# A change to a kernel

A Trainium2 kernel in Tile for eight cores. Each change is traced through the code before it is run; then its result is given, and at the end why.

## The reference

~~~python
import numpy as np
import jax
import jax.numpy as jnp
def _softmax(x, axis=-1):
    return jax.nn.softmax(x, axis=axis)
def _gelu(x):
    return jax.nn.gelu(x, approximate=True)
def _silu(x):
    return jax.nn.silu(x)
def _sigmoid(x):
    return jax.nn.sigmoid(x)
def _layernorm(x, axis=-1, eps=1e-05):
    m = jnp.mean(x, axis=axis, keepdims=True)
    v = jnp.var(x, axis=axis, keepdims=True)
    return (x - m) / jnp.sqrt(v + eps)
def _scatter_add(tgt, idx, src, axis=0):
    return tgt.at[idx].add(src)
def _segment_sum(src, seg, n):
    return jax.ops.segment_sum(src, seg, n)
kernel_name = 'mk_rec_standalone_d1_rec_r8_7e6605'
def setup_float32(seed: int=0):
    np.random.seed(seed)
    _w = jnp.asarray
    def _rec_inputs():
        import jax
        import jax.numpy as jnp
        _rk = jax.random.key(0)
        r_emb_inputs = 7.22013e-05 + 1.00017 * jax.random.normal(jax.random.fold_in(_rk, 1), (2048, 16, 256), jnp.float32)
        return r_emb_inputs
    r_emb_inputs = _rec_inputs()
    def _L0_rec_setup():
        import jax, jax.numpy as jnp
        import numpy as np
        NUM_FIELDS = 16
        EMBED = 256
        BATCH = 256
        NUM_PAIRS = NUM_FIELDS * (NUM_FIELDS - 1) // 2
        key = jax.random.key(0)
        k1, k2, k3 = jax.random.split(key, 3)
        emb_inputs = jax.random.normal(k1, (BATCH, NUM_FIELDS, EMBED), dtype=jnp.float32)
        bound = 1.0 / np.sqrt(NUM_PAIRS)
        weight = jax.random.uniform(k2, (NUM_PAIRS, EMBED, EMBED), dtype=jnp.float32, minval=-bound, maxval=bound)
        bias = jax.random.uniform(k3, (NUM_PAIRS, EMBED), dtype=jnp.float32, minval=-bound, maxval=bound)
        return {'emb_inputs': emb_inputs, 'weight': weight, 'bias': bias}
    _L0_rec_all = _L0_rec_setup()
    _L0_rec_in = {k: v for k, v in _L0_rec_all.items() if k in ('weight', 'bias')}
    del _L0_rec_all
    return {'r_emb_inputs': r_emb_inputs, 'L0_rec_weight': _L0_rec_in['weight'], 'L0_rec_bias': _L0_rec_in['bias']}
def reference_float32(r_emb_inputs, L0_rec_weight, L0_rec_bias):
    import jax
    import jax.numpy as jnp
    def _L0_rec_ref(emb_inputs, weight, bias):
        import jax, jax.numpy as jnp
        import numpy as np
        NUM_FIELDS = 16
        EMBED = 256
        BATCH = 256
        NUM_PAIRS = NUM_FIELDS * (NUM_FIELDS - 1) // 2
        row_idx, col_idx = np.triu_indices(NUM_FIELDS, k=1)
        p = emb_inputs[:, row_idx]
        q = emb_inputs[:, col_idx]
        out = jnp.einsum('bpe,pef->bpf', p, weight) * q + bias
        return out
    y = _L0_rec_ref(r_emb_inputs, L0_rec_weight, L0_rec_bias)
    return y
_drawn_inputs = setup_float32
def setup_float32(seed=0):
    import zlib
    import numpy as np
    out = dict(_drawn_inputs(seed))
    spreads = {}
    factors = {}
    for name, (base, spread) in spreads.items():
        noise = np.random.default_rng([zlib.crc32(name.encode()), seed]).standard_normal(out[name].shape)
        drawn = base * np.exp(spread * noise) if base else spread * noise
        out[name] = jnp.asarray(drawn.astype(out[name].dtype))
    for name, factor in factors.items():
        out[name] = (out[name] * factor).astype(out[name].dtype)
    return out
def setup_inputs():
    return {k: jnp.asarray(v).astype(jnp.bfloat16) for k, v in setup_float32(0).items()}
def reference(**inputs):
    out = reference_float32(**{k: v.astype(jnp.float32) for k, v in inputs.items()})
    return jax.tree.map(lambda v: v.astype(jnp.bfloat16), out)
~~~

## The kernel

This version passes the check below.

~~~python
import numpy as np
import concourse.bass as bass
from concourse import mybir
from concourse.libnrt import (
    PhysicalAddress,
    get_dma_mask_from_physical,
    logical_to_physical_core_id,
)
from concourse.masks import make_identity
F, E, P = 16, 256, 128
PAIRS = [(i, j) for i in range(F) for j in range(i + 1, F)]
NP = len(PAIRS)
CH = 8
NCH = NP // CH
BT = 2
BF = mybir.dt.bfloat16
F32 = mybir.dt.float32
MUL, ADD = mybir.AluOpType.mult, mybir.AluOpType.add
NARM = 256
def input_shard_spec():
    return {"r_emb_inputs": (("core_a", "core_b", "hbm"), None, None)}
def segments(p0, n):
    out = []
    for p in range(p0, p0 + n, 2):
        (i0, j0), (i1, j1) = PAIRS[p], PAIRS[p + 1]
        out.append((p, [(0, 2, i0, j0)] if i0 == i1 else [(0, 1, i0, j0), (1, 1, i1, j1)]))
    return out
def kernel(tc, ins, outs):
    nc = tc.nc
    x, w, bias = ins["r_emb_inputs"], ins["L0_rec_weight"], ins["L0_rec_bias"]
    out = outs[0]
    POOL, SP = mybir.EngineType.Pool, mybir.EngineType.SP
    with (
        tc.sbuf_pool(name="const", bufs=1) as const,
        tc.sbuf_pool(name="wts", bufs=1) as wpool,
        tc.sbuf_pool(name="res", bufs=3) as rpool,
        tc.sbuf_pool(name="tmp", bufs=4) as tpool,
        tc.psum_pool(name="ps", bufs=4) as ps,
        tc.psum_pool(name="psb", bufs=2) as psb,
        tc.psum_pool(name="pst", bufs=2) as pst,
    ):
        ident = const.tile([P, P], BF, name="ident")
        make_identity(nc, ident[:])
        bias_sb = const.tile([NP, E], BF, name="bias_sb")
        xs = const.tile([P, BT, F, E], BF, name="xs")
        xT = const.tile([P, F - 1, 2, BT * P], BF, name="xT")
        slots = [const.tile([P, BT, CH, E], BF, name=f"slot{p}") for p in range(1, 8)]
        for b in range(BT):
            nc.sync.dma_start(out=xs[:, b], in_=x[b * P : (b + 1) * P])
        nc.scalar.dma_start(out=bias_sb[:], in_=bias[:, :])
        wt = [wpool.tile([P, CH, 2, E], BF, name=f"wt{k}") for k in range(4)]
        def load_w(c):
            nc.scalar.dma_start(
                out=wt[c % 4][:],
                in_=w[c * CH : (c + 1) * CH].rearrange("n (p k) f -> p n k f", k=2),
            )
        done_T = set()
        def transpose_field(i):
            if i in done_T:
                return
            done_T.add(i)
            pt = pst.tile([P, 2, BT * P], BF, name="pt")
            for b in range(BT):
                xv = xs[:, b, i].rearrange("p (e k) -> p k e", k=2)
                for k in range(2):
                    nc.tensor.transpose(pt[:, k, b * P : (b + 1) * P], xv[:, k], ident[:])
            nc.scalar.copy(xT[:, i], pt[:])
        with tc.collective(
            replica_groups=[list(range(8))],
            shared_outs=[s[:] for s in slots],
            sems=8,
        ) as cc:
            rsem, credit = cc.sems[:7], cc.sems[7]
            for c in range(NCH):
                load_w(c)
                res = rpool.tile([P, BT, CH, E], BF, name="res")
                for p, segs in segments(c * CH, CH):
                    for _, _, i, _ in segs:
                        transpose_field(i)
                    r = p - c * CH
                    bp = psb.tile([P, 2, E], F32, name="bp")
                    for h in range(2):
                        nc.tensor.matmul(
                            bp[:, h],
                            lhsT=ident[:NP, p + h : p + h + 1].broadcast_to([NP, P]),
                            rhs=bias_sb[:],
                            start=True,
                            stop=True,
                        )
                    bb = tpool.tile([P, 2, E], BF, name="bb")
                    nc.scalar.copy(bb[:], bp[:])
                    for b in range(BT):
                        acc = ps.tile([P, 2, E], F32, name="acc")
                        for o, n, i, j in segs:
                            for k in range(2):
                                nc.tensor.matmul(
                                    acc[:, o : o + n],
                                    lhsT=xT[:, i, k, b * P : (b + 1) * P],
                                    rhs=wt[c % 4][:, r + o : r + o + n, k],
                                    start=k == 0,
                                    stop=k == 1,
                                )
                        t = tpool.tile([P, 2, E], BF, name="t")
                        for o, n, i, j in segs:
                            nc.vector.tensor_tensor(
                                t[:, o : o + n], acc[:, o : o + n], xs[:, b, j : j + n], MUL
                            )
                        nc.vector.tensor_tensor(res[:, b, r : r + 2], t[:], bb[:], ADD)
                for arm in tc.SwitchCoreId([POOL, SP], n=NARM):
                    lg = arm.logical
                    rank, first = lg % 8, lg - lg % 8
                    def target(r):
                        me = arm.pa.phys
                        dst = logical_to_physical_core_id(first + r, arm.node_id_4, trn_type="TRN2")
                        pa = PhysicalAddress.from_phys(dst)
                        return pa, get_dma_mask_from_physical(me, dst)
                    if rank == 0:
                        for r in range(8):
                            src = res if r == 0 else slots[r - 1]
                            if r:
                                cc.wait_inc(rsem[r - 1], 16 if r < 4 else 8, acquire=[src[:]])
                            for b in range(BT):
                                row = r * BT * P + b * P
                                nc.sync.dma_start(
                                    out=out[row : row + P, c * CH : (c + 1) * CH, :],
                                    in_=src[:, b],
                                )
                        if c + 1 < NCH:
                            for r in range(1, 8):
                                pa, mask = target(r)
                                cc.remote_sem_update(
                                    credit,
                                    pid=pa.pnc,
                                    routing_id=pa.rid,
                                    dma_engine_mask=mask & -mask,
                                    release=[slots[r - 1][:]],
                                )
                    else:
                        pa, mask = target(0)
                        if c:
                            cc.wait_inc(
                                credit, 1, acquire_for_writing=[slots[rank - 1][:]], block_collective=True
                            )
                        cc.remote_dma(
                            slots[rank - 1][:].rearrange("p b n e -> p (b n e)"),
                            res[:].rearrange("p b n e -> p (b n e)"),
                            remote_sem=rsem[rank - 1],
                            pid=pa.pnc,
                            routing_id=pa.rid,
                            dma_engine_mask=mask,
                        )
~~~

## The check

Each version is built for the chip and then run in the instruction-level simulator with its race detector on. The run must end, and the outputs must be finite and agree with the reference within bounds. A version can fail by a data race, a semaphore race, a deadlock, NaN or inf, wrong values, a read of memory that it has not written, or a refusal by the build. The simulator fills memory that was never written with NaN and refuses most reads of bytes that still belong to an earlier tile. Tile gives a tile its slot at its first write; tiles of one tag take their slots in the order in which the code first writes them, while other ready work may be reordered; a deadlock over slots is found when the kernel is built.

## Change 1, to the kernel above

~~~diff
--- before.py
+++ after.py
@@ -1,4 +1,3 @@
-import numpy as np
 import concourse.bass as bass
 from concourse import mybir
 from concourse.libnrt import (
@@ -10,13 +9,17 @@
 F, E, P = 16, 256, 128
 PAIRS = [(i, j) for i in range(F) for j in range(i + 1, F)]
 NP = len(PAIRS)
+BT = 2
 CH = 8
-NCH = NP // CH
-BT = 2
+ROUNDS = [(0, 2), (2, 6)] + [(p, CH) for p in range(8, NP, CH)]
+NR = len(ROUNDS)
+NW = 4
 BF = mybir.dt.bfloat16
 F32 = mybir.dt.float32
 MUL, ADD = mybir.AluOpType.mult, mybir.AluOpType.add
 NARM = 256
+FEEDER = {0: 2, 1: 3}
+FED = {2: 0, 3: 1}
 def input_shard_spec():
     return {"r_emb_inputs": (("core_a", "core_b", "hbm"), None, None)}
 def segments(p0, n):
@@ -25,6 +28,10 @@
         (i0, j0), (i1, j1) = PAIRS[p], PAIRS[p + 1]
         out.append((p, [(0, 2, i0, j0)] if i0 == i1 else [(0, 1, i0, j0), (1, 1, i1, j1)]))
     return out
+def part(tile, n):
+    return tile[:, : BT * n * E]
+def blocks(ap):
+    return ap.rearrange("p (b n e) -> p b n e", b=BT, e=E)
 def kernel(tc, ins, outs):
     nc = tc.nc
     x, w, bias = ins["r_emb_inputs"], ins["L0_rec_weight"], ins["L0_rec_bias"]
@@ -32,28 +39,35 @@
     POOL, SP = mybir.EngineType.Pool, mybir.EngineType.SP
     with (
         tc.sbuf_pool(name="const", bufs=1) as const,
-        tc.sbuf_pool(name="wts", bufs=1) as wpool,
         tc.sbuf_pool(name="res", bufs=3) as rpool,
         tc.sbuf_pool(name="tmp", bufs=4) as tpool,
         tc.psum_pool(name="ps", bufs=4) as ps,
         tc.psum_pool(name="psb", bufs=2) as psb,
         tc.psum_pool(name="pst", bufs=2) as pst,
     ):
-        ident = const.tile([P, P], BF, name="ident")
-        make_identity(nc, ident[:])
         bias_sb = const.tile([NP, E], BF, name="bias_sb")
         xs = const.tile([P, BT, F, E], BF, name="xs")
         xT = const.tile([P, F - 1, 2, BT * P], BF, name="xT")
-        slots = [const.tile([P, BT, CH, E], BF, name=f"slot{p}") for p in range(1, 8)]
-        for b in range(BT):
-            nc.sync.dma_start(out=xs[:, b], in_=x[b * P : (b + 1) * P])
+        heads = [const.tile([P, BT * ROUNDS[0][1] * E], BF, name=f"head{p}") for p in range(1, 8)]
+        slots = [const.tile([P, BT * CH * E], BF, name=f"slot{p}") for p in range(1, 8)]
+        wt = [const.tile([P, CH * 2 * E], BF, name=f"wt{k}") for k in range(NW)]
+        wv = [t[:].rearrange("p (n k f) -> p n k f", k=2, f=E) for t in wt]
+        ident = const.tile([P, P], BF, name="ident")
+        xv = x.rearrange("(b p) f e -> p b f e", p=P)
+        def load_x(eng, f0, f1):
+            eng.dma_start(out=xs[:, :, f0:f1], in_=xv[:, :, f0:f1])
+        def load_w(eng, slot, p0, n, at=0):
+            eng.dma_start(
+                out=wv[slot][:, at : at + n],
+                in_=w[p0 : p0 + n].rearrange("n (p k) f -> p n k f", k=2),
+            )
+        load_x(nc.sync, 0, 3)
+        load_w(nc.scalar, 0, 0, 2)
         nc.scalar.dma_start(out=bias_sb[:], in_=bias[:, :])
-        wt = [wpool.tile([P, CH, 2, E], BF, name=f"wt{k}") for k in range(4)]
-        def load_w(c):
-            nc.scalar.dma_start(
-                out=wt[c % 4][:],
-                in_=w[c * CH : (c + 1) * CH].rearrange("n (p k) f -> p n k f", k=2),
-            )
+        load_x(nc.sync, 3, 9)
+        load_w(nc.scalar, 0, 2, 6, at=2)
+        load_x(nc.sync, 9, F)
+        make_identity(nc, ident[:])
         done_T = set()
         def transpose_field(i):
             if i in done_T:
@@ -61,91 +75,109 @@
             done_T.add(i)
             pt = pst.tile([P, 2, BT * P], BF, name="pt")
             for b in range(BT):
-                xv = xs[:, b, i].rearrange("p (e k) -> p k e", k=2)
+                v = xs[:, b, i].rearrange("p (e k) -> p k e", k=2)
                 for k in range(2):
-                    nc.tensor.transpose(pt[:, k, b * P : (b + 1) * P], xv[:, k], ident[:])
+                    nc.tensor.transpose(pt[:, k, b * P : (b + 1) * P], v[:, k], ident[:])
             nc.scalar.copy(xT[:, i], pt[:])
+        def compute(p0, n, res):
+            ws, w0 = (0, p0) if p0 < CH else ((p0 // CH) % NW, 0)
+            for p, segs in segments(p0, n):
+                for _, _, i, _ in segs:
+                    transpose_field(i)
+                r = p - p0
+                bp = psb.tile([P, 2, E], F32, name="bp")
+                for h in range(2):
+                    nc.tensor.matmul(
+                        bp[:, h],
+                        lhsT=ident[:NP, p + h : p + h + 1].broadcast_to([NP, P]),
+                        rhs=bias_sb[:],
+                        start=True,
+                        stop=True,
+                    )
+                bb = tpool.tile([P, 2, E], BF, name="bb")
+                nc.scalar.copy(bb[:], bp[:])
+                for b in range(BT):
+                    acc = ps.tile([P, 2, E], F32, name="acc")
+                    for o, m, i, j in segs:
+                        for k in range(2):
+                            nc.tensor.matmul(
+                                acc[:, o : o + m],
+                                lhsT=xT[:, i, k, b * P : (b + 1) * P],
+                                rhs=wv[ws][:, w0 + r + o : w0 + r + o + m, k],
+                                start=k == 0,
+                                stop=k == 1,
+                            )
+                    t = tpool.tile([P, 2, E], BF, name="t")
+                    for o, m, i, j in segs:
+                        nc.vector.tensor_tensor(
+                            t[:, o : o + m], acc[:, o : o + m], xs[:, b, j : j + m], MUL
+                        )
+                    nc.vector.tensor_tensor(res[:, b, r : r + 2], t[:], bb[:], ADD)
         with tc.collective(
             replica_groups=[list(range(8))],
-            shared_outs=[s[:] for s in slots],
-            sems=8,
+            shared_outs=[s[:] for s in heads + slots + wt],
+            sems=7 + 7 + NW + 2,
         ) as cc:
-            rsem, credit = cc.sems[:7], cc.sems[7]
-            for c in range(NCH):
-                load_w(c)
-                res = rpool.tile([P, BT, CH, E], BF, name="res")
-                for p, segs in segments(c * CH, CH):
-                    for _, _, i, _ in segs:
-                        transpose_field(i)
-                    r = p - c * CH
-                    bp = psb.tile([P, 2, E], F32, name="bp")
-                    for h in range(2):
-                        nc.tensor.matmul(
-                            bp[:, h],
-                            lhsT=ident[:NP, p + h : p + h + 1].broadcast_to([NP, P]),
-                            rhs=bias_sb[:],
-                            start=True,
-                            stop=True,
-                        )
-                    bb = tpool.tile([P, 2, E], BF, name="bb")
-                    nc.scalar.copy(bb[:], bp[:])
-                    for b in range(BT):
-                        acc = ps.tile([P, 2, E], F32, name="acc")
-                        for o, n, i, j in segs:
-                            for k in range(2):
-                                nc.tensor.matmul(
-                                    acc[:, o : o + n],
-                                    lhsT=xT[:, i, k, b * P : (b + 1) * P],
-                                    rhs=wt[c % 4][:, r + o : r + o + n, k],
-                                    start=k == 0,
-                                    stop=k == 1,
-                                )
-                        t = tpool.tile([P, 2, E], BF, name="t")
-                        for o, n, i, j in segs:
-                            nc.vector.tensor_tensor(
-                                t[:, o : o + n], acc[:, o : o + n], xs[:, b, j : j + n], MUL
-                            )
-                        nc.vector.tensor_tensor(res[:, b, r : r + 2], t[:], bb[:], ADD)
+            hsem, rsem, wsem = cc.sems[:7], cc.sems[7:14], cc.sems[14 : 14 + NW]
+            credit, wcredit = cc.sems[14 + NW :]
+            for c, (p0, n) in enumerate(ROUNDS):
+                res = rpool.tile([P, BT * CH * E], BF, name="res")
+                compute(p0, n, blocks(part(res, n)))
+                land, lsem = (heads, hsem) if c == 0 else (slots, rsem)
                 for arm in tc.SwitchCoreId([POOL, SP], n=NARM):
                     lg = arm.logical
                     rank, first = lg % 8, lg - lg % 8
                     def target(r):
-                        me = arm.pa.phys
                         dst = logical_to_physical_core_id(first + r, arm.node_id_4, trn_type="TRN2")
                         pa = PhysicalAddress.from_phys(dst)
-                        return pa, get_dma_mask_from_physical(me, dst)
+                        return pa, get_dma_mask_from_physical(arm.pa.phys, dst)
+                    def send(r, dst, src, sem):
+                        pa, mask = target(r)
+                        cc.remote_dma(
+                            dst, src, remote_sem=sem, pid=pa.pnc, routing_id=pa.rid, dma_engine_mask=mask
+                        )
+                    def signal(r, sem, release):
+                        pa, mask = target(r)
+                        cc.remote_sem_update(
+                            sem, pid=pa.pnc, routing_id=pa.rid, dma_engine_mask=mask & -mask, release=release
+                        )
+                    if rank not in FEEDER:
+                        for k in [1, 2, 3] if c == 0 else [c + 3]:
+                            if k * CH < NP:
+                                load_w(nc.sync, k % NW, k * CH, CH)
                     if rank == 0:
                         for r in range(8):
-                            src = res if r == 0 else slots[r - 1]
+                            src = part(res if r == 0 else land[r - 1], n)
                             if r:
-                                cc.wait_inc(rsem[r - 1], 16 if r < 4 else 8, acquire=[src[:]])
-                            for b in range(BT):
-                                row = r * BT * P + b * P
-                                nc.sync.dma_start(
-                                    out=out[row : row + P, c * CH : (c + 1) * CH, :],
-                                    in_=src[:, b],
-                                )
-                        if c + 1 < NCH:
-                            for r in range(1, 8):
-                                pa, mask = target(r)
-                                cc.remote_sem_update(
-                                    credit,
-                                    pid=pa.pnc,
-                                    routing_id=pa.rid,
-                                    dma_engine_mask=mask & -mask,
-                                    release=[slots[r - 1][:]],
-                                )
-                    else:
-                        pa, mask = target(0)
-                        if c:
-                            cc.wait_inc(
-                                credit, 1, acquire_for_writing=[slots[rank - 1][:]], block_collective=True
+                                cc.wait_inc(lsem[r - 1], 16 if r < 4 else 8, acquire=[src])
+                            row = r * BT * P
+                            nc.sync.dma_start(
+                                out=out[row : row + BT * P, p0 : p0 + n, :].rearrange(
+                                    "(b p) n e -> p b n e", p=P
+                                ),
+                                in_=blocks(src),
                             )
-                        cc.remote_dma(
-                            slots[rank - 1][:].rearrange("p b n e -> p (b n e)"),
-                            res[:].rearrange("p b n e -> p (b n e)"),
-                            remote_sem=rsem[rank - 1],
-                            pid=pa.pnc,
-                            routing_id=pa.rid,
-                            dma_engine_mask=mask,
+                    elif c >= 2:
+                        cc.wait_inc(
+                            credit, 1, acquire_for_writing=[slots[rank - 1][:]], block_collective=True
                         )
+                    if rank:
+                        send(0, part(land[rank - 1], n), part(res, n), lsem[rank - 1])
+                    for k in [1, 2] if c == 0 else [c + 2]:
+                        if k * CH >= NP:
+                            continue
+                        if rank in FED:
+                            if rank == 3 and k >= NW:
+                                cc.wait_inc(wcredit, 1, acquire_for_writing=[wt[k % NW][:]], block_collective=True)
+                            send(FED[rank], wt[k % NW][:], wt[k % NW][:], wsem[k % NW])
+                        if rank in FEEDER:
+                            cc.wait_inc(wsem[k % NW], 16, acquire=[wt[k % NW][:]])
+                    done_k = c - 1
+                    if rank == 0 and c >= 1 and c + 1 < NR:
+                        for r in range(1, 8):
+                            rel = [slots[r - 1][:]]
+                            if r == 2:
+                                rel.append(wt[done_k % NW][:])
+                            signal(r, credit, rel)
+                    if rank == 1 and c >= 1 and (done_k + NW) * CH < NP:
+                        signal(3, wcredit, [wt[done_k % NW][:]])
~~~

### Trace

1. Diff, in order.
   - `import numpy` goes. `ROUNDS` replaces equal chunks: (0,2), (2,6), (8,8) … (112,8), so NR = 16. `FEEDER` and `FED` pair 2→0 and 3→1.
   - `part` and `blocks` give flat slices and a 4-D view.
   - `wt` moves to `const`, flat, viewed by `wv`. `heads` (7 tiles) are new, and `slots` become flat.
   - x arrives in three field ranges, and weights of pairs 0–7 in two loads. `make_identity` comes later.
   - `compute` holds the old arithmetic, with `ws, w0`.
   - `shared_outs` gains `heads` and `wt`. The semaphores are 7 `hsem`, 7 `rsem`, 4 `wsem`, `credit` and `wcredit`, 20 in all.
   - The arms gain weight loads for ranks 2–7, weight sends 2→0 and 3→1, `wsem` waits, and `wcredit`. `credit` starts at c = 2.

2. Space per partition, in bytes: bias 512, xs 16384, xT 15360, heads 7·2048 = 14336, slots 57344, wt 32768, ident 256, res 24576, two tmp tags 8192. The sum is 169728, far below the roughly 208 KiB that the Trainium skill's SBUF page leaves. PSUM is 4 + 2 + 2 banks, with `acc` and `bp` each exactly one 2 KiB bank.

3. Are the inputs written before their first reads? Round 0 handles (0,1) and (0,2), so fields 0–2, written by `load_x(nc.sync, 0, 3)`. Round 1 handles (0,3)…(0,8), fields 3–8, written by the second load. Fields 9–15 come from the third. Each row-half `b` maps through "(b p) f e -> p b f e" to the same rows as the old per-b loads. `ident` is written by `make_identity` before the first `transpose_field` in code order.

4. Weight indexing. Round 0 gives `ws, w0 = (0, 0)` and reads wv[0] entries 0–1. Round 1 gives (0, 2) and reads entries 2–7, written by `load_w(nc.scalar, 0, 2, 6, at=2)`. Round c ≥ 2 has p0 = 8(c−1), chunk k = c−1, slot (c−1)%4. The last, c = 15, is chunk 14 in slot 2.

5. Do the mixed segments still accumulate correctly? At p = 14 the pairs are (0,15) and (1,2): both k matmuls of the first half finish before the second half's `start`. That `start` clears bits over the bank but not data, and the first half has no matmul left to add. Values stay.

6. Ranks 2–7 loads. Round 0 loads chunks 1, 2, 3; round c loads chunk c+3 into slot (c−1)%4. That slot's last local reader is round c's own `compute`, earlier in code, so Tile orders the overwrite after those matmuls. For ranks 2 and 3 the slot's old chunk c−1 was also a remote source: for c = 4, chunk 3, sent at c = 1, precedes the load of chunk 7 in slot 3, and that source read is a tracked access like `res`. The last load is chunk 14 at c = 11.

7. Is a fed chunk present in the feeder when sent? Round 0 sends 1 and 2, both loaded above in the same arm. Round 1 sends 3. Round c sends c+2, which was loaded at round c−1 (c = 2: chunk 4, loaded at c = 1). Rank 0 waits in the same rounds on `wsem[k % NW]`; chunk k is acquired at round k−2 (chunk 1 at round 0) and consumed at round k+1. The last is k = 14 at c = 12, consumed at c = 15.

8. May rank 2 overwrite rank 0's slot too early? At c = 2 it sends chunk 4 into wt[0], last read on rank 0 by round 1. The credit consumed at c = 2 was signalled by rank 0 at c = 1 with `rel.append(wt[done_k % NW][:])`, done_k = 0. In general the send at c targets slot (c−2)%4, and the credit from c−1 released exactly that slot. Rank 2's wait names only `slots[rank - 1]`; could the weight send move ahead of it? `block_collective=True` stands on that wait, and both sends follow it as collective operations, so the omitted tile costs no order.

9. Rank 3→1. Rank 3 waits `wcredit` for k = 4…14, c = 2…12: 11 waits. Rank 1 signals for c ≥ 1 with (c+3)·8 < 120, c = 1…11: 11 signals. The slot released at c is (c−1)%4, and the next send at c+1 hits (c+3)%4, the same one.

10. Can two increments meet one wait? For `wcredit`, rank 1's signal at c = 2 follows its wait for chunk 4, which rank 3 sent only after consuming the first credit. For `credit`, rank 0's c = 2 signal follows arrival of data that each sender issued after its c = 2 wait; signals c = 1…14 and waits c = 2…15 are 14 each. For `wsem[0]`, chunk 8 is sent at c = 6 after a credit given at c = 5, while chunk 4 was awaited at c = 2. `hsem` is used once; `rsem` first at c = 1 and next only behind a credit. That separate pair is what permits two uncredited rounds.

11. Is 16 the right count on `wsem`? For 2→0 the code already waits 16 for r < 4. For 3→1, both belong to that same four-core group, which one die holds by the Trainium skill's hierarchy of two dies of four cores. The mask helper's body is not printed; 16 is the consistent count.

12. Deadlock? Rank 0 at c waits for slots from all ranks, then for chunk c+2. Rank 3 sends its result before its `wcredit` wait, so rank 0 does not hang on that wait in the same round. The `wcredit` wanted at c comes from rank 1's round c−1, needing chunk c+1, sent at rank 3's round c−1. Rank 1's round-c result needs, from c = 2, chunk c−1, acquired at c−3 (chunk 1 at round 0). Every edge goes to an earlier round or an earlier line.

13. Shapes of sends and stores. Round 0 moves 1024 elements into a 1024-element head. Round 1 moves 3072 of a 4096-element slot, source and destination packed alike, and the store reads `blocks(src)` with n = 6. Releasing the whole slot names unwritten bytes at c = 1, but a release only orders accesses; the store reads only the 3072. Output columns 0–1, 2–7, 8–15 … 112–119 tile all 120, and rows r·256 + b·128 + p match the former ones.

14. Weighing. No fault met. The riskiest access is rank 2's weight send into rank 0's wt[(c+2)%4], closed by the `rel.append(wt[done_k % NW][:])` release together with the blocking credit wait; next is the count of 16 for 3→1. The forecast is that the run ends with agreeing values.

Verdict before the run: it passes the check (chance of passing: 77 in 100).

### Result

The version failed with a semaphore race.

~~~text
concourse.bass_interp.WorkerRaceCondition: Worker process crashed during simulation: 4 (exit code 1)
Worker 4 raised bass_rust.SemaphoreRace: Pool (I-3169) waits for semaphore $120 collective_19_88 >= 1, which can be met by core 1 (I-1794) (incremented it to 1) and also by core 1 (I-3161) (incremented it to 2): on hardware the wait may pass after either.
~~~

## Trying a fix

A Pool wait for one count can be met by two increments from core 1. Only `signal(3, wcredit, ...)` sends such counts from rank 1, so I-3169 is likely rank 3's wait at c = 2, with I-1794 and I-3161 rank 1's signals at c = 1 and c = 2. The added `cc.wait_inc(wsem[k % NW], 16, ...)` executes nothing by default: it delays users of chunk 4's slot wt[0]. Signal c = 2 releases wt[1], so it need not follow chunk 4, contrary to step 10, and nothing puts it after rank 3's wait. A repair must put signal c after chunk c+2, which rank 3 sends behind its wait at c. Blocking rank 1's `wsem` wait does so. Rank 0 needs none: its `credit` signals follow stores of results sent behind the previous credit.

~~~diff
--- before.py
+++ after.py
@@ -172,5 +172,7 @@
                             send(FED[rank], wt[k % NW][:], wt[k % NW][:], wsem[k % NW])
                         if rank in FEEDER:
-                            cc.wait_inc(wsem[k % NW], 16, acquire=[wt[k % NW][:]])
+                            cc.wait_inc(
+                                wsem[k % NW], 16, acquire=[wt[k % NW][:]], block_collective=rank == 1
+                            )
                     done_k = c - 1
                     if rank == 0 and c >= 1 and c + 1 < NR:
~~~

Each `wcredit` signal now stands behind the arrival of a chunk sent after rank 3 consumed the previous credit. The 11 signals and 11 waits are unchanged, and no space is added. Rank 1 blocks at c after its result is sent; the chunk it awaits needs only signals of round c-1, so no cycle arises. The remaining risks are the unproven count of 16 for 3→1, on which the Pool now blocks, and a fault that the first race hid. Chance of passing: 82 in 100.

The patched version passed the check.

The run confirms the cause and the count of 16 for 3→1; the patched version was not run on a chip. The patch cures the race but adds surplus order: the blocking waits at c = 0, 1 and 12 order no pair of credits, and each holds rank 1's later sends. "Each `wcredit` signal" and "must put signal c after chunk c+2" hold only from c = 2: signal 1 has no earlier credit. "Must" is also too strict: one `wcredit` semaphore per slot would do as well, since the next signal for a slot follows the read of a chunk that rank 3 sent after its wait for the previous one.

## Why change 1 failed

The message and the settled default of `cc.wait_inc` decide it: a wait that two unordered increments can meet is a race. Before the change, weights needed no credit, and each result from c = 1 on followed a blocking `credit` wait.

On a chip only the checker objects: the signal for wt[1] comes after the release of wt[0], so either count implies that slot 0 is free (not run).

The trace in hindsight. Step 10 went wrong: "rank 1's signal at c = 2 follows its wait for chunk 4". It took a `cc.wait_inc` without `block_collective=True` for a blocking wait. Comparing the acquired `wt[k % NW]` with the released `wt[done_k % NW]`, and counting the chunks 1, 2 and 3, which rank 3 sends without a credit because `k >= NW` is false for them, would have shown up to four signals ahead of any wait: chunk 4 is first read in round 5.

The same step's `wsem[0]` reason leans on the same error ("awaited at c = 2"). Its conclusion holds because the releases at c = 5, on rank 0 and on rank 1, follow round 5's reads of chunk 4. Its `credit` argument is sound: from c = 2 each sender's data is sent after a blocking wait, and rank 0 signals after that data is stored.

Step 12 repeats the error: it has rank 0 wait at c "for chunk c+2", and rank 1's signal at c−1 "needing chunk c+1". In the failing version neither wait executes, and that signal needs only chunk c−2, which round c−1 reads; the finding of no deadlock stands, since the true edges go further back. In the patched version rank 1's wait does execute, and its edge to rank 3's send still leads back to round c−1.

Step 9's 11 signals and 11 waits are right, but equal totals do not order them.

To carry over. For each wait on a remote semaphore, check that every increment it does not count is ordered after that wait, or after the increments that it counts. Buffers that share one credit semaphore need this check across all of them, above all when the first sends need no credit. Do not count on a `cc.wait_inc` without `block_collective=True` to give that order by itself: by default it executes nothing, but delays users of a buffer it acquires.
